# A change to a kernel

A Trainium2 kernel in Tile for eight cores. Each change is traced through the code before it is run; then its result is given, and at the end why.

## The inputs

From the reference program:

~~~python
kernel_name = 'mk_flamingo_gated_d1_seqx_r8_b2fb42'
~~~

The reference program's inputs, by name, type and shape, before any split over the cores:

~~~text
x: bfloat16 [16, 128, 128]
ctx_1024: bfloat16 [16, 77, 128]
g_xattn: bfloat16 [1]
g_ffn: bfloat16 [1]
L0_xattn_wq: bfloat16 [8, 8]
L0_xattn_bq: bfloat16 [8]
L0_xattn_wk: bfloat16 [8, 8]
L0_xattn_bk: bfloat16 [8]
L0_xattn_wv: bfloat16 [8, 8]
L0_xattn_bv: bfloat16 [8]
L0_xattn_wo: bfloat16 [128, 128]
L0_xattn_bo: bfloat16 [128]
L0_ffn_switch_w: bfloat16 [128, 8]
L0_ffn_switch_b: bfloat16 [8]
L0_ffn_w1: bfloat16 [8, 128, 512]
L0_ffn_b1: bfloat16 [8, 512]
L0_ffn_w2: bfloat16 [8, 512, 128]
L0_ffn_b2: bfloat16 [8, 128]
~~~

## The kernel

This version passes the check below.

~~~python
import contextlib
import math
import concourse.bass as bass
import concourse.tile as tile
from concourse import mybir
from concourse.libnrt import PhysicalAddress, get_fabric, logical_to_physical_core_id
F32 = mybir.dt.float32
BF16 = mybir.dt.bfloat16
I32 = mybir.dt.int32
U32 = mybir.dt.uint32
ALU = mybir.AluOpType
ACT = mybir.ActivationFunctionType
AX = mybir.AxisListType
ET = mybir.EngineType
ALL = ("core_a", "core_b", "hbm")
def input_shard_spec():
    return {"x": (ALL, None, None), "ctx_1024": (ALL, None, None)}
def bc(ap, dim, n):
    shape = list(ap.shape)
    return ap.unsqueeze(dim).broadcast_to(shape[:dim] + [n] + shape[dim:])
def sends_to_rank0(arm):
    node, rank = arm.node_id_4, arm.logical % 8
    cores = [PhysicalAddress.from_phys(logical_to_physical_core_id(arm.logical - rank + r, node), node_id=node)
             for r in range(8)]
    to = cores[0]
    masks = [get_fabric().get_dma_mask(c.rid, int(c.se_id), to.rid, int(to.se_id)) for c in cores]
    return rank, to, masks
def kernel(tc, ins, outs):
    nc = tc.nc
    V, S, G, T, SP = nc.vector, nc.scalar, nc.gpsimd, nc.tensor, nc.sync
    x, ctx = ins["x"], ins["ctx_1024"]
    out = outs[0]
    NB, SQ, D = 2, 128, 128
    SK, H, HD = 77, 16, 8
    E, F, C = 8, 512, 4
    EPS = 1e-5
    scale = 1.0 / math.sqrt(128.0)
    es = contextlib.ExitStack()
    with es:
        es.enter_context(tc.manual_schedule(
            engines={ET.PE, ET.DVE, ET.Activation, ET.Pool, ET.SP}))
        cst = es.enter_context(tc.sbuf_pool(name="cst", bufs=1))
        wk = es.enter_context(tc.sbuf_pool(name="wk", bufs=2))
        ps = es.enter_context(tc.psum_pool(name="ps", bufs=2))
        es_pa = es.enter_context(contextlib.ExitStack())
        pa = es_pa.enter_context(tc.psum_pool(name="pa", bufs=2))
        es_pc = es.enter_context(contextlib.ExitStack())
        pc = es_pc.enter_context(tc.psum_pool(name="pc", bufs=1))
        ident = cst.tile([128, 128], BF16, name="ident")
        nident = cst.tile([128, 128], BF16, name="nident")
        identp = cst.tile([128, 128], BF16, name="identp")
        mones = cst.tile([128, 128], BF16, name="mones")
        hm_ = cst.tile([128, H], BF16, name="hm_")
        m4 = cst.tile([128, 4], BF16, name="m4")
        pidx = cst.tile([128, 1], F32, name="pidx")
        eio = cst.tile([128, E], F32, name="eio")
        eps = cst.tile([128, 1], F32, name="eps")
        grp = cst.tile([128, 1], F32, name="grp")
        m1 = cst.tile([128, 2], F32, name="m1")
        ones = cst.tile([128, 128], BF16, name="ones")
        zer = cst.tile([128, 512], BF16, name="zer")
        ctx_sb = cst.tile([SK, NB, D], BF16, name="ctx_sb")
        ctxa = cst.tile([SK, NB, H, HD + 1], BF16, name="ctxa")
        x_sb = [cst.tile([SQ, D], BF16, name=f"x_sb{b}") for b in range(NB)]
        wk_r, wq_r, wv_r = [cst.tile([128, HD], BF16, name=f"wrep{i}") for i in range(3)]
        bq_r, bv_r = [cst.tile([128, 1], BF16, name=f"brep{i}") for i in range(2)]
        wo_sb = cst.tile([D, D], BF16, name="wo_sb")
        g2 = cst.tile([128, 2], BF16, name="g2")
        bo_sb = cst.tile([1, D], BF16, name="bo_sb")
        sw_sb = cst.tile([D, E], BF16, name="sw_sb")
        sb_sb = cst.tile([128, E], BF16, name="sb_sb")
        b1_sb = cst.tile([128, F], BF16, name="b1_sb")
        b2_sb = cst.tile([E, D], BF16, name="b2_sb")
        w1_sb = [cst.tile([D, 4, F], BF16, name=f"w1_sb{i}") for i in range(2)]
        w2_sb = [cst.tile([128, 4, C, D], BF16, name=f"w2_sb{i}") for i in range(2)]
        def col(ap):
            return bc(ap[:].unsqueeze(1), 0, H)
        S.preload_act_table_set("natural_log_exp_and_others")
        V.memset(ident[:], 0.0)
        V.memset(hm_[:], 1.0)
        V.memset(mones[:], -1.0 / D)
        V.memset(zer[:], 0.0)
        V.memset(b1_sb[:], 0.0)
        SP.dma_start(out=x_sb[0][:], in_=x[0, :, :])
        SP.dma_start(out=wq_r[:], in_=bc(ins["L0_xattn_wq"][:, :], 0, H))
        SP.dma_start(out=ctx_sb[:], in_=ctx[:, :, :].rearrange("b k d -> k b d"))
        SP.dma_start(out=x_sb[1][:], in_=x[1, :, :])
        SP.dma_start(out=wo_sb[:], in_=ins["L0_xattn_wo"][:, :])
        SP.dma_start(out=g2[:, 0:1], in_=ins["g_xattn"][:].unsqueeze(0).broadcast_to([128, 1]))
        SP.dma_start(out=g2[:, 1:2], in_=ins["g_ffn"][:].unsqueeze(0).broadcast_to([128, 1]))
        SP.dma_start(out=bo_sb[:], in_=ins["L0_xattn_bo"][:].unsqueeze(0))
        SP.dma_start(out=sb_sb[:], in_=ins["L0_ffn_switch_b"][:].unsqueeze(0).broadcast_to([128, E]))
        for g in range(4):
            SP.dma_start(out=b1_sb[32 * g : 32 * g + E], in_=ins["L0_ffn_b1"][:, :])
        SP.dma_start(out=b2_sb[:], in_=ins["L0_ffn_b2"][:, :])
        for hf in range(2):
            e4 = slice(4 * hf, 4 * hf + 4)
            SP.dma_start(out=w1_sb[hf][:], in_=ins["L0_ffn_w1"][e4, :, :].rearrange("e d f -> d e f"))
        for hf in range(2):
            e4 = slice(4 * hf, 4 * hf + 4)
            SP.dma_start(out=w2_sb[hf][:], in_=ins["L0_ffn_w2"][e4, :, :].rearrange("e (p c) d -> p e c d", c=C))
        V.memset(eps[:], EPS)
        V.memset(ones[:], 1.0)
        for g in range(4):
            V.memset(grp[32 * g : 32 * g + 32], float(g))
        V.memset(m1[:, 0:1], -1.0)
        V.memset(m1[:, 1:2], -0.5)
        G.dma_start(out=wk_r[:], in_=bc(ins["L0_xattn_wk"][:, :], 0, H))
        G.affine_select(out=ident[:], in_=ident[:], compare_op=ALU.not_equal, fill=1.0, base=0,
                        pattern=[[-1, 128]], channel_multiplier=1)
        G.affine_select(out=hm_[:], in_=hm_[:], compare_op=ALU.is_ge, fill=0.0, base=0,
                        pattern=[[-HD, H]], channel_multiplier=1)
        G.affine_select(out=hm_[:], in_=hm_[:], compare_op=ALU.is_ge, fill=0.0, base=HD - 1,
                        pattern=[[HD, H]], channel_multiplier=-1)
        G.dma_start(out=bq_r[:], in_=col(ins["L0_xattn_bq"]))
        G.dma_start(out=wv_r[:], in_=bc(ins["L0_xattn_wv"][:, :], 0, H))
        G.dma_start(out=sw_sb[:], in_=ins["L0_ffn_switch_w"][:, :])
        G.dma_start(out=bv_r[:], in_=col(ins["L0_xattn_bv"]))
        G.iota(pidx[:], pattern=[[0, 1]], base=0, channel_multiplier=1, allow_small_or_imprecise_dtypes=True)
        G.memset(ctxa[:], 1.0)
        G.tensor_copy(ctxa[:, :, :, :HD], ctx_sb[:].rearrange("k b (h d) -> k b h d", d=HD))
        wblk = [cst.tile([128, H, HD], BF16, name=f"wblk{i}") for i in range(3)]
        def block_diag(eng, i, w):
            eng.tensor_tensor(wblk[i][:], bc(w[:], 1, H), bc(hm_[:], 2, HD), ALU.mult)
        def flat(t):
            return t[:].rearrange("p h i -> p (h i)")
        block_diag(G, 2, wv_r)
        dm = pc.tile([128, 2, 512], F32, name="pc")
        def warm(n, t):
            for _ in range(n):
                T.matmul(t, mones[:], mones[:], start=True, stop=True)
        dmv = dm[:, 0, :128]
        V.tensor_scalar(nident[:], ident[:], -1.0, None, ALU.mult)
        G.tensor_copy(identp[:].rearrange("k (j p) -> k j p", j=2), ident[:].rearrange("k (p j) -> k j p", j=2))
        V.tensor_reduce(m4[:], hm_[:].rearrange("p (g j) -> p j g", j=4), axis=AX.X, op=ALU.max)
        def stats_v(src, tag):
            st = wk.tile([128, 6], F32, name="st" + tag)
            V.bn_stats(st[:], src)
            mv = wk.tile([128, 2], F32, name="mv" + tag)
            V.bn_aggr(mv[:], st[:])
            return mv
        def rstd_s(mv, tag):
            rs = wk.tile([128, 1], F32, name="rs" + tag)
            S.activation(rs[:], mv[:, 1:2], ACT.Ln, bias=eps[:])
            S.activation(rs[:], rs[:], ACT.Exp, scale=-0.5)
            return rs
        xc = [wk.tile([128, D], BF16, name="xc") for b in range(NB)]
        mvq, rsq, dq, xnT, qT, kc = [[None] * 2 for _ in range(6)]
        def q_stats(b):
            mvq[b] = stats_v(x_sb[b][:], "q")
            rsq[b] = rstd_s(mvq[b], "q")
            V.tensor_scalar(xc[b][:], x_sb[b][:], mvq[b][:, 0:1], None, ALU.subtract)
        def q_diag(b):
            dq[b] = wk.tile([128, 128], BF16, name="dq")
            V.tensor_scalar(dq[b][:], ident[:], rsq[b][:], None, ALU.mult)
        def pairs(t):
            return t[:].rearrange("k (p j) -> k j p", j=2)
        def q_trans(b, n=0):
            tp = ps.tile([128, 128], F32, name="ps")
            warm(n, tp[:])
            T.matmul(tp[:], xc[b][:], pairs(dq[b]), start=True, stop=True)
            xnT[b] = wk.tile([128, 128], BF16, name="xnT")
            S.copy(xnT[b][:], tp[:])
        def q_proj(b):
            qp = ps.tile([128, 128], F32, name="ps")
            T.matmul(qp[:], mqk[:], xnT[b][:], start=True, stop=True)
            qT[b] = wk.tile([128, 128], BF16, name="qT")
            S.activation(qT[b][:], qp[:], ACT.Identity, bias=bqk[:])
        def keys(b, ct):
            kc[b] = cst.tile([128, 4, SK], BF16, name=f"kc{b}")
            V.tensor_tensor(kc[b][:], bc(ct, 1, 4), bc(m4[:], 2, SK), ALU.mult)
        warm(24, dmv)
        mvq[0] = stats_v(x_sb[0][:], "q")
        rsq[0] = rstd_s(mvq[0], "q")
        block_diag(V, 1, wq_r)
        block_diag(V, 0, wk_r)
        V.tensor_scalar(xc[0][:], x_sb[0][:], mvq[0][:, 0:1], None, ALU.subtract)
        mp = pa.tile([128, 128], F32, name="pa")
        T.matmul(mp[:], flat(wblk[1]), flat(wblk[0]), start=True, stop=True)
        mqk = cst.tile([128, 128], BF16, name="mqk")
        S.copy(mqk[:], mp[:])
        q_diag(0)
        warm(2, dmv)
        q_trans(0)
        ct = pa.tile([128, 2, 256], F32, name="pa")
        T.matmul(ct[:, 0, :SK], ctx_sb[:, 0, :], ident[:SK, :SK], start=True, stop=True)
        T.matmul(ct[:, 1, :SK], ctx_sb[:, 1, :], ident[:SK, :SK], start=True, stop=True)
        mvq[1] = stats_v(x_sb[1][:], "q")
        rsq[1] = wk.tile([128, 1], F32, name="rsq")
        keys(0, ct[:, 0, :SK])
        warm(4, dmv)
        bqp = pa.tile([128, 1], F32, name="pa")
        T.matmul(bqp[:], flat(wblk[0]), bq_r[:], start=True, stop=True)
        bqk = cst.tile([128, 1], F32, name="bqk")
        S.activation(rsq[1][:], mvq[1][:, 1:2], ACT.Ln, bias=eps[:])
        S.copy(bqk[:], bqp[:])
        q_proj(0)
        S.activation(rsq[1][:], rsq[1][:], ACT.Exp, scale=-0.5)
        V.tensor_scalar(xc[1][:], x_sb[1][:], mvq[1][:, 0:1], None, ALU.subtract)
        keys(1, ct[:, 1, :SK])
        dq[1] = wk.tile([128, 128], BF16, name="dq")
        S.activation(dq[1][:], ident[:], ACT.Identity, scale=rsq[1][:])
        pT = [wk.tile([SK, H, 128], BF16, name="pT") for b in range(NB)]
        ep, et, mx = {}, {}, {}
        def energies(b, hf):
            ep[b, hf] = pa.tile([128, 2, 512], F32, name="pa")
            for gg in range(2):
                g = 2 * hf + gg
                r = slice(32 * g, 32 * g + 32)
                T.matmul(ep[b, hf][:, gg, : 4 * SK], qT[b][r], kc[b][r], start=True, stop=True,
                         tile_position=(32 * g, 0))
        def row_max(b, hf):
            mx[b, hf] = wk.tile([128, 2, 4], BF16, name="mx")
            V.tensor_reduce(
                mx[b, hf][:], ep[b, hf][:, :, : 4 * SK].rearrange("p g (j k) -> p g j k", k=SK),
                axis=AX.X, op=ALU.max)
        def open_t(b, hf):
            et[b, hf] = (pa if hf else pc).tile([SK, 2, 4, 128], F32, name="pa" if hf else "pc")
        def energies_t(b, hf):
            if (b, hf) not in et:
                open_t(b, hf)
            for j in range(4):
                for gg in range(2):
                    g = 2 * hf + gg
                    r = slice(32 * g, 32 * g + 32)
                    T.matmul(et[b, hf][:, gg, j], kc[b][r, j], qT[b][r], start=(j == 0), stop=False,
                             tile_position=(32 * g, 0))
        def pad(b, hf, n):
            for _ in range(n):
                T.matmul(et[b, hf][:, 0].rearrange("k j q -> k (j q)"), zer[:, :SK], zer[:], start=False,
                         stop=False)
        def minus_max(b, hf, ggs=(0, 1)):
            for gg in ggs:
                for j in range(4):
                    T.matmul(et[b, hf][:, gg, j], mx[b, hf][:, gg, j : j + 1].broadcast_to([128, SK]),
                             nident[:], start=False, stop=(j == 3))
        def exps(b, hf):
            S.activation(pT[b][:, 8 * hf : 8 * hf + 8], et[b, hf][:].rearrange("k g j q -> k (g j) q"),
                         ACT.Exp, scale=scale)
        op_, rz, on, onT, x1, xt, pp, x1s = [[None] * 2 for _ in range(8)]
        def open_av(b):
            op_[b] = ps.tile([128, H, HD + 1], F32, name="ps")
        def av(b):
            for h in range(H):
                T.matmul(op_[b][:, h], pT[b][:, h], ctxa[:, b, h], start=True, stop=True)
        def norm_a(b):
            rz[b] = wk.tile([128, H], F32, name="rz")
            V.reciprocal(rz[b][:], op_[b][:, :, HD])
        def norm_b(b):
            on[b] = wk.tile([128, H, HD], BF16, name="on")
            V.tensor_mul(on[b][:], op_[b][:, :, :HD], bc(rz[b][:], 2, HD))
        def norm_t(b):
            tp = ps.tile([128, 128], BF16, name="ps")
            T.transpose(tp[:], on[b][:].rearrange("p h d -> p (h d)"), ident[:])
            return tp
        def norm_c(b, tp):
            onT[b] = wk.tile([128, 128], BF16, name="onT")
            V.tensor_scalar(onT[b][:], tp[:], tg[:, 0:1], None, ALU.mult)
        def open_rows(b):
            pp[b] = pd.tile([128, 4, 128], F32, name="pd")
        def project(b):
            if pp[b] is None:
                open_rows(b)
            x1[b], xt[b] = r, t = pp[b][:, 0], pp[b][:, 1]
            T.matmul(r, identp[:], x_sb[b][:], start=True, stop=False)
            T.matmul(t, x_sb[b][:], identp[:], start=False, stop=False)
            T.matmul(r, tgo[:], bo2, start=False, stop=False)
            T.matmul(t, bo2, tgo[:], start=False, stop=False)
        def project_o(b):
            r, t = x1[b], xt[b]
            T.matmul(r, onT[b][:], wvo, start=False, stop=False)
            T.matmul(t, wvo, onT[b][:], start=False, stop=True)
        tp = ps.tile([128, 128], BF16, name="ps")
        T.transpose(tp[:], wo_sb[:], ident[:])
        woT = cst.tile([128, 128], BF16, name="woT")
        S.copy(woT[:], tp[:])
        tg = cst.tile([128, 2], F32, name="tg")
        S.activation(tg[:], g2[:], ACT.Exp, scale=2.0)
        G.tensor_scalar(tg[:], tg[:], 1.0, None, ALU.add)
        G.tensor_tensor(tg[:], tg[:], m1[:, 0:1].broadcast_to([128, 2]), ALU.pow)
        G.tensor_scalar(tg[:], tg[:], -2.0, 1.0, ALU.mult, ALU.add)
        tgo = cst.tile([128, 128], BF16, name="tgo")
        G.tensor_scalar(tgo[:], ones[:], tg[:, 0:1], 1.0 / 128, ALU.mult, ALU.mult)
        G.iota(eio[:], pattern=[[1, E]], base=0, channel_multiplier=0,
               allow_small_or_imprecise_dtypes=True)
        warm(3, dmv)
        energies(0, 0)
        row_max(0, 0)
        energies(0, 1)
        row_max(0, 1)
        energies_t(0, 0)
        q_trans(1)
        pad(0, 0, 1)
        q_proj(1)
        minus_max(0, 0)
        exps(0, 0)
        prow = cst.tile([128, 1], F32, name="prow")
        V.scalar_tensor_tensor(prow[:], grp[:], -32.0, pidx[:], ALU.mult, ALU.add)
        V.tensor_tensor(prow[:], prow[:], grp[:], ALU.subtract)
        sel = [cst.tile([128, 128], BF16, name=f"sel{i}") for i in range(2)]
        for i in range(2):
            V.tensor_scalar(sel[i][:], prow[:].broadcast_to([128, 128]), 4.0 * i, None, ALU.is_equal)
        energies_t(0, 1)
        energies(1, 0)
        row_max(1, 0)
        minus_max(0, 1)
        exps(0, 1)
        mp = ps.tile([128, 256], F32, name="ps")
        T.matmul(mp[:, :128], flat(wblk[2]), woT[:], start=True, stop=True)
        T.matmul(mp[:, 128:], bv_r[:].broadcast_to([128, 128]), woT[:], start=True, stop=False)
        T.matmul(mp[:, 128:], ones[:1, :], bo_sb[:], start=False, stop=True)
        wo2 = cst.tile([128, 256], BF16, name="wo2")
        S.copy(wo2[:], mp[:])
        wvo, bo2 = wo2[:, :128], wo2[:, 128:]
        sp_ = ps.tile([128, 128], F32, name="ps")
        warm(1, sp_[:])
        T.matmul(sp_[:, :E], ident[:], sw_sb[:], start=True, stop=False)
        T.matmul(sp_[:, :E], mones[:], sw_sb[:], start=False, stop=True)
        swf = cst.tile([D, E], F32, name="swf")
        S.copy(swf[:], sp_[:, :E])
        energies_t(1, 0)
        open_t(1, 1)
        energies(1, 1)
        row_max(1, 1)
        minus_max(1, 0)
        exps(1, 0)
        open_av(0)
        av(0)
        norm_a(0)
        energies_t(1, 1)
        norm_b(0)
        minus_max(1, 1, (0,))
        tp0 = norm_t(0)
        minus_max(1, 1, (1,))
        exps(1, 1)
        norm_c(0, tp0)
        es_pc.close()
        es_pa.close()
        pf = es.enter_context(tc.psum_pool(name="pf", bufs=4))
        pd = es.enter_context(tc.psum_pool(name="pd", bufs=2))
        project(0)
        project_o(0)
        mine = [cst.tile([128, D], BF16, name=f"mine{b}") for b in range(NB)]
        every = [cst.tile([128, 8, 2, D], BF16, name=f"every{b}") for b in range(NB)]
        outv = out[:, :, :].rearrange("(r b) (p j) d -> b p r (j d)", b=NB, j=2)
        w1v = [t[:].rearrange("d e (p c) -> d e c p", c=C) for t in w1_sb]
        b1v = b1_sb[:].rearrange("e (p c) -> e c p", c=C)
        R = [dict() for _ in range(NB)]
        def f_stats_a(b):
            R[b]["mv"] = stats_v(x1[b], "f")
        def f_xb(b):
            r = R[b]
            r["xb"] = wk.tile([128, D], BF16, name="xb")
            V.tensor_scalar(r["xb"][:], x1[b], r["mv"][:, 0:1], None, ALU.subtract)
        def f_stats_b(b):
            R[b]["rs"] = rstd_s(R[b]["mv"], "f")
            f_xb(b)
        def f_stats_g(b):
            r = R[b]
            r["rs"] = wk.tile([128, 1], F32, name="rsg")
            G.tensor_scalar(r["rs"][:], r["mv"][:, 1:2], EPS, None, ALU.add)
            G.tensor_tensor(r["rs"][:], r["rs"][:], m1[:, 1:2], ALU.pow)
        def f_keep(b):
            x1s[b] = wk.tile([128, D], F32, name="x1s")
            S.copy(x1s[b][:], x1[b])
        def f_tf(b):
            r = R[b]
            r["tf"] = wk.tile([128, 128], F32, name="tf")
            V.tensor_copy(r["tf"][:], xt[b])
        def f_logits_mm(b):
            r = R[b]
            r["lp"] = pp[b][:, 2, :E]
            T.matmul(r["lp"], r["tf"][:], swf[:], start=True, stop=True)
        def f_lg(b):
            r = R[b]
            r["lg"] = wk.tile([128, E], F32, name="lg")
            V.scalar_tensor_tensor(r["lg"][:], r["lp"], r["rs"][:], sb_sb[:], ALU.mult, ALU.add)
        def f_df(b):
            r = R[b]
            r["df"] = wk.tile([128, 128], BF16, name="df")
            V.tensor_scalar(r["df"][:], ident[:], r["rs"][:], None, ALU.mult)
        def f_xT_mm(b):
            r = R[b]
            r["tp"] = pp[b][:, 3] if b else ps.tile([128, 128], F32, name="ps")[:]
            T.matmul(r["tp"], r["xb"][:], r["df"][:], start=True, stop=True)
        def f_xT(b):
            r = R[b]
            r["xT"] = wk.tile([128, 128], BF16, name="xT")
            V.tensor_copy(r["xT"][:], r["tp"])
        def f_top(b):
            r = R[b]
            r["top"] = wk.tile([128, 8], F32, name="top")
            V.max(r["top"][:], r["lg"][:])
            r["nm"] = wk.tile([128, 1], F32, name="nm")
            V.tensor_scalar(r["nm"][:], r["top"][:, 0:1], -0.5, None, ALU.mult)
        def f_index(b):
            r = R[b]
            ix = wk.tile([128, 8], U32, name="ix")
            V.max_index(ix[:], r["top"][:], r["lg"][:])
            r["ixf"] = wk.tile([128, 1], F32, name="ixf")
            V.tensor_copy(r["ixf"][:], ix[:, 0:1])
        def f_prob_b(b):
            r = R[b]
            r["th"] = wk.tile([128, E], F32, name="th")
            S.activation(r["th"][:], r["lg"][:], ACT.Tanh, bias=r["nm"][:], scale=0.5)
        def f_prob_c(b):
            r = R[b]
            r["dn"] = wk.tile([128, E], F32, name="dn")
            V.tensor_scalar(r["dn"][:], r["th"][:], -1.0, 1.0, ALU.mult, ALU.add)
        def f_prob_d(b):
            V.reciprocal(R[b]["dn"][:], R[b]["dn"][:])
        def f_prob_e(b):
            r = R[b]
            z = r["z"] = wk.tile([128, 1], F32, name="z")
            V.scalar_tensor_tensor(r["dn"][:], r["th"][:], 1.0, r["dn"][:], ALU.add, ALU.mult, accum_out=z[:])
        def f_prob_f(b):
            r = R[b]
            r["pg"] = wk.tile([128, 1], F32, name="pg")
            V.reciprocal(r["pg"][:], r["z"][:])
            V.tensor_tensor(r["pg"][:], r["pg"][:], tg[:, 1:2], ALU.mult)
        def f_gate(b):
            r = R[b]
            r["pm"] = wk.tile([128, E], F32, name="pm")
            if b == 0:
                V.tensor_scalar(r["pm"][:], eio[:], r["ixf"][:], None, ALU.is_equal)
            else:
                V.tensor_scalar(r["pm"][:], eio[:], r["ixf"][:], r["pg"][:], ALU.is_equal, ALU.mult)
            r["pmb"] = wk.tile([128, E], BF16, name="pmb")
            G.tensor_copy(r["pmb"][:], r["pm"][:])
        def f_gate_t(b):
            r = R[b]
            T.matmul(pp[b][:E, 3], r["pmb"][:], ident[:], start=True, stop=True)
            r["pmT"] = wk.tile([E, 128], BF16, name="pmT")
            V.tensor_copy(r["pmT"][:], pp[b][:E, 3])
        def l2_bias(b):
            T.matmul(pp[b][:, 2], R[b]["pmT"][:], b2_sb[:], start=True, stop=True)
        def gate_bias(b):
            r = R[b]
            to = wk.tile([128, D], F32, name="accb")
            V.tensor_tensor(to[:], pp[b][:, 2], r["acc"][0][:], ALU.add)
            r["acc"][0] = to
        def merge(b):
            r = R[b]
            to = wk.tile([128, D], F32, name="accm")
            V.tensor_tensor(to[:], r["acc"][0][:], r["acc"][1][:], ALU.add)
            r["acc"] = [to, to]
        def final(b):
            r = R[b]
            V.scalar_tensor_tensor(mine[b][:], r["acc"][0][:], r["pg"][:], x1s[b][:], ALU.mult, ALU.add)
        def l1_bias(b, es):
            for e in es:
                R[b].setdefault("hp", {})[e] = pf.tile([128, C, 128], F32, name="pf")
            for c in range(C):
                for e in es:
                    g = 32 * (e % 4)
                    r = slice(g, g + 32)
                    T.matmul(R[b]["hp"][e][:, c], b1v[r, c], sel[e // 4][r], start=(c == 0), stop=False,
                             tile_position=(g, 0))
        def layer1(b, e):
            for c in range(C):
                T.matmul(R[b]["hp"][e][:, c], w1v[e // 4][:, e % 4, c], R[b]["xT"][:], start=False,
                         stop=(c == C - 1))
        def act(b, e):
            h = R[b].setdefault("h", {})
            h[e] = wk.tile([128, C, 128], BF16, name=f"h{e}")
            S.activation(h[e][:], R[b]["hp"][e][:], ACT.Gelu_apprx_tanh)
        def layer2(b, e):
            r = R[b]
            pool = pd if (b, e) in ((0, 3), (0, 6), (1, 1), (1, 4), (1, 7)) else ps
            r["yp", e] = pool.tile([128, D], F32, name="pd" if pool is pd else "ps")
            for c in range(C):
                T.matmul(r["yp", e][:], r["h"][e][:, c], w2_sb[e // 4][:, e % 4, c],
                         start=(c == 0), stop=(c == C - 1))
        def gate(b, e, merged=False):
            r = R[b]
            k = 0 if merged else e % 2
            if b and e == E - 1:
                to = mine[b]
            else:
                to = wk.tile([128, D], F32, name=f"acc{e % 4}")
            acc = r.setdefault("acc", [x1s[b] if b else None, None])
            y, g = r["yp", e][:], r["pm"][:, e : e + 1]
            if acc[k] is None:
                V.tensor_scalar(to[:], y, g, None, ALU.mult)
            else:
                V.scalar_tensor_tensor(to[:], y, g, acc[k][:], ALU.mult, ALU.add)
            acc[k] = to
        open_av(1)
        f_stats_a(0)
        R[0]["rs"] = rstd_s(R[0]["mv"], "f")
        S.preload_act_table_set("gelu_apprx_tanh_and_others")
        f_tf(0)
        f_xb(0)
        av(1)
        l1_bias(0, range(4))
        norm_a(1)
        f_df(0)
        project(1)
        f_xT_mm(0)
        f_logits_mm(0)
        norm_b(1)
        f_xT(0)
        tp1 = norm_t(1)
        f_lg(0)
        norm_c(1, tp1)
        layer1(0, 0)
        project_o(1)
        act(0, 0)
        layer1(0, 1)
        f_top(0)
        f_index(0)
        f_gate(0)
        f_stats_a(1)
        f_stats_g(1)
        f_prob_b(0)
        act(0, 1)
        f_tf(1)
        f_xb(1)
        layer1(0, 2)
        f_keep(0)
        act(0, 2)
        layer1(0, 3)
        layer2(0, 0)
        gate(0, 0)
        f_gate_t(0)
        l1_bias(0, (4, 5))
        act(0, 3)
        layer1(0, 4)
        l2_bias(0)
        f_df(1)
        f_logits_mm(1)
        act(0, 4)
        layer2(0, 1)
        f_xT_mm(1)
        gate(0, 1)
        gate_bias(0)
        f_xT(1)
        layer1(0, 5)
        act(0, 5)
        f_prob_c(0)
        f_lg(1)
        f_prob_d(0)
        f_top(1)
        f_keep(1)
        layer2(0, 2)
        l1_bias(0, (6, 7))
        layer1(0, 6)
        f_prob_b(1)
        act(0, 6)
        f_index(1)
        f_prob_e(0)
        layer1(0, 7)
        act(0, 7)
        gate(0, 2)
        f_prob_f(0)
        layer2(0, 3)
        f_prob_c(1)
        gate(0, 3)
        layer2(0, 4)
        f_prob_d(1)
        gate(0, 4)
        f_prob_e(1)
        layer2(0, 5)
        f_prob_f(1)
        gate(0, 5)
        f_gate(1)
        l1_bias(1, range(4))
        for e in range(4):
            layer1(1, e)
            act(1, e)
        with tc.collective(replica_groups=[list(range(8))], shared_outs=[t[:] for t in every], sems=NB) as cc:
            f_gate_t(1)
            layer2(0, 6)
            gate(0, 6)
            layer2(0, 7)
            gate(0, 7)
            l2_bias(1)
            layer2(1, 0)
            gate(1, 0)
            merge(0)
            layer2(1, 1)
            gate(1, 1)
            gate_bias(1)
            final(0)
            l1_bias(1, range(4, 8))
            for e in range(4, 8):
                layer1(1, e)
                act(1, e)
            for e in range(2, 8):
                layer2(1, e)
                gate(1, e, e > 5)
                if e == 5:
                    merge(1)
            for arm in tc.SwitchCoreId([ET.Pool, ET.SP]):
                rank, to, masks = sends_to_rank0(arm)
                for b in range(NB):
                    for j in range(2):
                        cc.remote_dma(every[b][64 * b : 64 * b + 64, rank, j], mine[b][64 * j : 64 * j + 64],
                                      remote_sem=cc.sems[b], pid=to.pnc, routing_id=to.rid,
                                      dma_engine_mask=masks[rank])
                if rank == 0:
                    for b in range(NB):
                        cc.wait_inc(cc.sems[b], 2 * sum(m.bit_count() for m in masks), acquire=[every[b][:]])
                        SP.dma_start(out=outv[b], in_=every[b][64 * b : 64 * b + 64].rearrange("p r j d -> p r (j d)"))
~~~

## The check

Each version is built for the chip and then run in the instruction-level simulator with its race detector on. The run must end, and the outputs must be finite and agree with the reference within bounds. A version can fail by a data race, a semaphore race, a deadlock, NaN or inf, wrong values, a read of memory that it has not written, or a refusal by the build. The simulator fills memory that was never written with NaN and refuses most reads of bytes that still belong to an earlier tile. Tile gives a tile its slot at its first write; tiles of one tag take their slots in the order in which the code first writes them, while other ready work may be reordered; a deadlock over slots is found when the kernel is built. The race detector takes semaphore waits and drains, with what follows from them, as order. Queue order serves between TensorE's matmuls and transposes, except in the row-tile case below; on another engine it does not order a compute instruction's write after an earlier compute instruction's read, whatever the distance. It also counts as data races, when nothing orders them, two engines on one PSUM bank and 32-partition quadrant, reads included; two matmuls from different row tiles of one tiling mode into one bank and quadrant; and two Pool instructions in which different Q7 cores both read or both write the same 16 partitions, the cores being counted from each operand's start partition. A wait on an engine's compute instruction covers its earlier compute instructions. Most reads of SBUF or PSUM bytes last written under another tensor's name are refused, padding included.

## Change 1, to the kernel above

~~~diff
--- before.py
+++ after.py
@@ -55,7 +55,7 @@
         pidx = cst.tile([128, 1], F32, name="pidx")
         eio = cst.tile([128, E], F32, name="eio")
         eps = cst.tile([128, 1], F32, name="eps")
-        grp = cst.tile([128, 1], F32, name="grp")
+        last = cst.tile([128, 2], F32, name="last")
         m1 = cst.tile([128, 2], F32, name="m1")
         ones = cst.tile([128, 128], BF16, name="ones")
         zer = cst.tile([128, 512], BF16, name="zer")
@@ -69,8 +69,8 @@
         bo_sb = cst.tile([1, D], BF16, name="bo_sb")
         sw_sb = cst.tile([D, E], BF16, name="sw_sb")
         sb_sb = cst.tile([128, E], BF16, name="sb_sb")
-        b1_sb = cst.tile([128, F], BF16, name="b1_sb")
         b2_sb = cst.tile([E, D], BF16, name="b2_sb")
+        w0_sb = [cst.tile([D, 4, F], BF16, name=f"w0_sb{i}") for i in range(2)]
         w1_sb = [cst.tile([D, 4, F], BF16, name=f"w1_sb{i}") for i in range(2)]
         w2_sb = [cst.tile([128, 4, C, D], BF16, name=f"w2_sb{i}") for i in range(2)]
         def col(ap):
@@ -80,7 +80,6 @@
         V.memset(hm_[:], 1.0)
         V.memset(mones[:], -1.0 / D)
         V.memset(zer[:], 0.0)
-        V.memset(b1_sb[:], 0.0)
         SP.dma_start(out=x_sb[0][:], in_=x[0, :, :])
         SP.dma_start(out=wq_r[:], in_=bc(ins["L0_xattn_wq"][:, :], 0, H))
         SP.dma_start(out=ctx_sb[:], in_=ctx[:, :, :].rearrange("b k d -> k b d"))
@@ -89,20 +88,20 @@
         SP.dma_start(out=g2[:, 0:1], in_=ins["g_xattn"][:].unsqueeze(0).broadcast_to([128, 1]))
         SP.dma_start(out=g2[:, 1:2], in_=ins["g_ffn"][:].unsqueeze(0).broadcast_to([128, 1]))
         SP.dma_start(out=bo_sb[:], in_=ins["L0_xattn_bo"][:].unsqueeze(0))
-        SP.dma_start(out=sb_sb[:], in_=ins["L0_ffn_switch_b"][:].unsqueeze(0).broadcast_to([128, E]))
-        for g in range(4):
-            SP.dma_start(out=b1_sb[32 * g : 32 * g + E], in_=ins["L0_ffn_b1"][:, :])
-        SP.dma_start(out=b2_sb[:], in_=ins["L0_ffn_b2"][:, :])
         for hf in range(2):
             e4 = slice(4 * hf, 4 * hf + 4)
-            SP.dma_start(out=w1_sb[hf][:], in_=ins["L0_ffn_w1"][e4, :, :].rearrange("e d f -> d e f"))
+            SP.dma_start(out=w1_sb[hf][: D - 1], in_=ins["L0_ffn_w1"][e4, : D - 1, :].rearrange("e d f -> d e f"))
+            SP.dma_start(out=w0_sb[hf][: D - 1], in_=bc(ins["L0_ffn_w1"][e4, D - 1, :], 0, D - 1))
+        for hf in range(2):
+            e4 = slice(4 * hf, 4 * hf + 4)
+            SP.dma_start(out=w1_sb[hf][D - 1 :], in_=ins["L0_ffn_b1"][e4, :].unsqueeze(0))
+        SP.dma_start(out=sb_sb[:], in_=ins["L0_ffn_switch_b"][:].unsqueeze(0).broadcast_to([128, E]))
+        SP.dma_start(out=b2_sb[:], in_=ins["L0_ffn_b2"][:, :])
         for hf in range(2):
             e4 = slice(4 * hf, 4 * hf + 4)
             SP.dma_start(out=w2_sb[hf][:], in_=ins["L0_ffn_w2"][e4, :, :].rearrange("e (p c) d -> p e c d", c=C))
         V.memset(eps[:], EPS)
         V.memset(ones[:], 1.0)
-        for g in range(4):
-            V.memset(grp[32 * g : 32 * g + 32], float(g))
         V.memset(m1[:, 0:1], -1.0)
         V.memset(m1[:, 1:2], -0.5)
         G.dma_start(out=wk_r[:], in_=bc(ins["L0_xattn_wk"][:, :], 0, H))
@@ -294,15 +293,17 @@
         q_proj(1)
         minus_max(0, 0)
         exps(0, 0)
-        prow = cst.tile([128, 1], F32, name="prow")
-        V.scalar_tensor_tensor(prow[:], grp[:], -32.0, pidx[:], ALU.mult, ALU.add)
-        V.tensor_tensor(prow[:], prow[:], grp[:], ALU.subtract)
-        sel = [cst.tile([128, 128], BF16, name=f"sel{i}") for i in range(2)]
-        for i in range(2):
-            V.tensor_scalar(sel[i][:], prow[:].broadcast_to([128, 128]), 4.0 * i, None, ALU.is_equal)
+        V.tensor_scalar(last[:, 0:1], pidx[:], D - 1.0, None, ALU.not_equal)
+        V.tensor_scalar(last[:, 1:2], pidx[:], D - 1.0, None, ALU.is_equal)
+        def w1_diff(eng, e):
+            w = w1_sb[e // 4][: D - 1, e % 4]
+            eng.tensor_tensor(w, w, w0_sb[e // 4][: D - 1, e % 4], ALU.subtract)
+        for e in (0, 1, 4, 5, 6):
+            w1_diff(G, e)
         energies_t(0, 1)
         energies(1, 0)
         row_max(1, 0)
+        w1_diff(V, 2)
         minus_max(0, 1)
         exps(0, 1)
         mp = ps.tile([128, 256], F32, name="ps")
@@ -322,6 +323,7 @@
         open_t(1, 1)
         energies(1, 1)
         row_max(1, 1)
+        w1_diff(V, 3)
         minus_max(1, 0)
         exps(1, 0)
         open_av(0)
@@ -338,13 +340,13 @@
         es_pa.close()
         pf = es.enter_context(tc.psum_pool(name="pf", bufs=4))
         pd = es.enter_context(tc.psum_pool(name="pd", bufs=2))
+        w1_diff(V, 7)
         project(0)
         project_o(0)
         mine = [cst.tile([128, D], BF16, name=f"mine{b}") for b in range(NB)]
         every = [cst.tile([128, 8, 2, D], BF16, name=f"every{b}") for b in range(NB)]
         outv = out[:, :, :].rearrange("(r b) (p j) d -> b p r (j d)", b=NB, j=2)
         w1v = [t[:].rearrange("d e (p c) -> d e c p", c=C) for t in w1_sb]
-        b1v = b1_sb[:].rearrange("e (p c) -> e c p", c=C)
         R = [dict() for _ in range(NB)]
         def f_stats_a(b):
             R[b]["mv"] = stats_v(x1[b], "f")
@@ -386,7 +388,7 @@
         def f_xT(b):
             r = R[b]
             r["xT"] = wk.tile([128, 128], BF16, name="xT")
-            V.tensor_copy(r["xT"][:], r["tp"])
+            V.tensor_scalar(r["xT"][:], r["tp"], last[:, 0:1], last[:, 1:2], ALU.mult, ALU.add)
         def f_top(b):
             r = R[b]
             r["top"] = wk.tile([128, 8], F32, name="top")
@@ -447,19 +449,11 @@
         def final(b):
             r = R[b]
             V.scalar_tensor_tensor(mine[b][:], r["acc"][0][:], r["pg"][:], x1s[b][:], ALU.mult, ALU.add)
-        def l1_bias(b, es):
-            for e in es:
-                R[b].setdefault("hp", {})[e] = pf.tile([128, C, 128], F32, name="pf")
+        def layer1(b, e):
+            hp = R[b].setdefault("hp", {})
+            hp[e] = pf.tile([128, C, 128], F32, name="pf")
             for c in range(C):
-                for e in es:
-                    g = 32 * (e % 4)
-                    r = slice(g, g + 32)
-                    T.matmul(R[b]["hp"][e][:, c], b1v[r, c], sel[e // 4][r], start=(c == 0), stop=False,
-                             tile_position=(g, 0))
-        def layer1(b, e):
-            for c in range(C):
-                T.matmul(R[b]["hp"][e][:, c], w1v[e // 4][:, e % 4, c], R[b]["xT"][:], start=False,
-                         stop=(c == C - 1))
+                T.matmul(hp[e][:, c], w1v[e // 4][:, e % 4, c], R[b]["xT"][:], start=True, stop=True)
         def act(b, e):
             h = R[b].setdefault("h", {})
             h[e] = wk.tile([128, C, 128], BF16, name=f"h{e}")
@@ -492,7 +486,6 @@
         f_tf(0)
         f_xb(0)
         av(1)
-        l1_bias(0, range(4))
         norm_a(1)
         f_df(0)
         project(1)
@@ -509,84 +502,85 @@
         layer1(0, 1)
         f_top(0)
         f_index(0)
-        f_gate(0)
         f_stats_a(1)
         f_stats_g(1)
-        f_prob_b(0)
+        f_gate(0)
         act(0, 1)
         f_tf(1)
         f_xb(1)
         layer1(0, 2)
-        f_keep(0)
         act(0, 2)
         layer1(0, 3)
+        f_prob_b(0)
         layer2(0, 0)
         gate(0, 0)
-        f_gate_t(0)
-        l1_bias(0, (4, 5))
         act(0, 3)
         layer1(0, 4)
-        l2_bias(0)
+        act(0, 4)
+        f_logits_mm(1)
         f_df(1)
-        f_logits_mm(1)
-        act(0, 4)
         layer2(0, 1)
         f_xT_mm(1)
         gate(0, 1)
-        gate_bias(0)
         f_xT(1)
         layer1(0, 5)
         act(0, 5)
+        f_lg(1)
         f_prob_c(0)
-        f_lg(1)
-        f_prob_d(0)
         f_top(1)
-        f_keep(1)
+        f_keep(0)
         layer2(0, 2)
-        l1_bias(0, (6, 7))
         layer1(0, 6)
-        f_prob_b(1)
         act(0, 6)
         f_index(1)
+        f_prob_d(0)
+        gate(0, 2)
+        f_gate_t(0)
+        f_prob_b(1)
         f_prob_e(0)
+        layer2(0, 3)
         layer1(0, 7)
         act(0, 7)
-        gate(0, 2)
+        gate(0, 3)
+        l2_bias(0)
         f_prob_f(0)
-        layer2(0, 3)
         f_prob_c(1)
-        gate(0, 3)
         layer2(0, 4)
+        layer1(1, 0)
+        act(1, 0)
         f_prob_d(1)
         gate(0, 4)
         f_prob_e(1)
+        gate_bias(0)
         layer2(0, 5)
+        layer1(1, 1)
+        act(1, 1)
         f_prob_f(1)
         gate(0, 5)
         f_gate(1)
-        l1_bias(1, range(4))
-        for e in range(4):
-            layer1(1, e)
-            act(1, e)
+        f_keep(1)
         with tc.collective(replica_groups=[list(range(8))], shared_outs=[t[:] for t in every], sems=NB) as cc:
-            f_gate_t(1)
             layer2(0, 6)
             gate(0, 6)
+            layer1(1, 2)
+            act(1, 2)
+            f_gate_t(1)
             layer2(0, 7)
+            layer1(1, 3)
+            act(1, 3)
+            l2_bias(1)
             gate(0, 7)
-            l2_bias(1)
-            layer2(1, 0)
-            gate(1, 0)
-            merge(0)
-            layer2(1, 1)
-            gate(1, 1)
-            gate_bias(1)
-            final(0)
-            l1_bias(1, range(4, 8))
+            for e in range(4):
+                layer2(1, e)
+                layer1(1, e + 4)
+                act(1, e + 4)
+                gate(1, e)
+                if e == 0:
+                    merge(0)
+                if e == 1:
+                    gate_bias(1)
+                    final(0)
             for e in range(4, 8):
-                layer1(1, e)
-                act(1, e)
-            for e in range(2, 8):
                 layer2(1, e)
                 gate(1, e, e > 5)
                 if e == 5:
~~~

### Trace

1. The hunks, in order.
   - `grp` gives way to `last` [128,2] F32.
   - `b1_sb` goes. `w0_sb` comes, two tiles of [128,4,512] BF16.
   - The memset of `b1_sb` goes.
   - The w1 load covers partitions 0..126. `w0_sb[hf][:127]` gets w1 row 127 broadcast. `w1_sb[hf][127:]` gets b1. `sb_sb` and `b2_sb` load later.
   - The `grp` memsets go.
   - `prow` and `sel` go. `last` is computed, and `w1_diff` runs on Pool for e = 0, 1, 4, 5, 6 and on VectorE for 2, 3, 7.
   - `b1v` goes. `f_xT` becomes a `tensor_scalar` with two pointer scalars.
   - `l1_bias` goes. `layer1` opens its own `pf` tile with start=True per column block.
   - The tail is reordered: layer1/act of batch 1 interleave with layer2, and `f_gate_t(0)`, `l2_bias(0)` and `gate_bias(0)` move later.

2. Algebra of the new layer 1. `xb` is x1 minus its mean, so the sum over d of the normalised row is about 0 and xT[127] = -sum of the others. Then sum w_d x_d = sum over d<127 of (w_d - w_127) x_d. Row 127 of `w1_sb` holds b1, and `last` makes xT[127] = tp·0 + 1 = 1, while other rows get tp·1 + 0. The bias is added once. Rounding the differences to BF16 and the inexact zero sum of BF16 `xb` add small errors. The formula closes.

3. Who writes the bytes. `w1_sb` partitions 0..126 come from one DMA and 127 from another, with shapes [127,4,512] and [1,4,512] on both sides. `w0_sb[:127]` receives a [127,4,512] broadcast source. The Trainium skill's DMA page allows a repeated source. 127 partitions put all data on one engine: 508 runs of 1 KiB, far below 65,535 descriptors. `w1_diff` reads only `[: D - 1]` of `w0_sb`, so its unwritten partition 127 is never read.

4. Operands of `w1_diff` and `f_xT`. The subtraction is BF16 from SBUF into SBUF with every operand starting at partition 0, legal on Pool and VectorE. Each Q7 core stays on its own 16 partitions, so no two cores meet. In `f_xT` the two pointer scalars are both F32, in SBUF, with one PSUM tensor input: legal. `pidx` is written by `G.iota` before `last` reads it.

5. `layer1` accumulation. Each column block is one matmul with start=True and stop=True over K=128. Four starts share a bank at disjoint columns, and nothing accumulates afterwards, so clearing the bits loses no data. Growth in SBUF is about 8 KiB against removed tiles of about 1.5 KiB, in a kernel of large tiles of 4 KiB each. Space is no concern.

6. `pf` slots, bufs=4. Tiles (0,0)..(0,3) take four. `layer1(0, 4)` needs the slot of (0,0), read last by `act(0, 0)`, which is issued earlier. Likewise `layer1(1, 0)` needs (0,4), read by `act(0, 4)` earlier. In the loop `for e in range(4)` `layer1(1, 4)` needs (1,0), and `act(1, 0)` precedes it. This closes.

7. `ps` slots, bufs=2. `layer2(0, 2)` needs the slot of (0,0), freed by `gate(0, 0)` earlier. `layer2(0, 4)` needs (0,1), freed by `gate(0, 1)`. `layer2(0, 5)` needs (0,2), freed by `gate(0, 2)`, which now stands before `f_gate_t(0)`. `layer2(0, 7)` needs (0,4), freed by `gate(0, 4)`. This closes.

8. `pd` slots, bufs=2. The membership line is untouched: `pool = pd if (b, e) in ((0, 3), (0, 6), (1, 1), (1, 4), (1, 7)) else ps`. `project(0)` first writes `pp[0]` (slot 0) and `project(1)` writes `pp[1]` (slot 1). The third tile of the tag is (0,3). Question: is either slot free when `layer2(0, 3)` is reached?

9. Before the change, the order was `f_gate_t(0)`, `l2_bias(0)`, `gate_bias(0)`, and much later `layer2(0, 3)`. The last access to `pp[0]` is the `pp[b][:, 2]` read in `gate_bias(0)`, so slot 0 was free for (0,3).

10. After the change, the printed order is:
    ~~~
    f_gate_t(0) ... layer2(0, 3), layer1(0, 7), act(0, 7), gate(0, 3), l2_bias(0), ..., layer2(0, 4), ..., gate(0, 4), ..., gate_bias(0)
    ~~~
    `l2_bias(0)` writes `pp[0][:, 2]` on TensorE after `layer2(0, 3)`, and `gate_bias(0)` reads it on VectorE later still. So `pp[0]` is live across `layer2(0, 3)`. `pp[1]` is live too: `f_gate_t(1)`, `l2_bias(1)` and `gate_bias(1)` access it inside the collective.

11. The cycle: `layer2(0, 3)` waits for a `pd` slot. Slot 0 is released only after `gate_bias(0)`, which needs `l2_bias(0)`, which stands behind `layer2(0, 3)` in the TensorE stream. Slot 1 needs `gate_bias(1)`, later yet. VectorE also stands at `gate(0, 3)`, which reads the tile that cannot be written, ahead of `gate_bias(0)`.

12. Could reordering open the cycle? `l2_bias(0)` and `layer2(0, 4)` have no data dependence on (0,3), so a free scheduler might move them, and `gate(0, 4)` and `gate_bias(0)` on VectorE, ahead. The kernel enters `tc.manual_schedule` with `engines={ET.PE, ET.DVE, ET.Activation, ET.Pool, ET.SP}`, naming both engines of the cycle, which by its name keeps their code order. With that order the cycle stands. The exact behaviour of that call is not printed, and that is the remaining doubt.

13. Remaining places. `f_gate(0)` and `f_prob_b(0)` still follow `f_top(0)`. `f_lg(1)` follows `f_logits_mm(1)` and `f_stats_g(1)`. `f_prob_c(0)` follows `f_prob_b(0)`. `final(0)` follows `merge(0)`, which follows `gate_bias(0)`. `f_keep(1)` precedes `gate(1, 0)`, which takes `x1s[1]` as its seed. The remote DMAs and `wait_inc` counts are unchanged.

14. Weighing: the algebra, loads, operands, and `pf` and `ps` rotations close. The `pd` tag needs a third slot at `layer2(0, 3)` while both holders still have later accesses on the same TensorE stream. In code order this is a certain slot deadlock, met when the kernel is built, before any value is computed. The forecast is a deadlock.

Verdict before the run: it deadlocks (chance of passing: 7 in 100).

### Result

The version deadlocked.

~~~text
concourse.bass_interp.DeadlockException: Deadlock detected!
Tile pd_630 (needed by I-631, InstMatmult from kernel.py::466) is waiting for a slot of tag 'pd' (without tag= or offset=, a tile's tag is its name) of pool 'pd' (bufs=2); all of that tag's slots are held by pd_443, pd_487.
If the tiles on a line above must be live at the same time, raise bufs= for their tag or give some of them another tag.
Core 0, ins I-632, InstMatmult from kernel.py::466 deadlocked waiting for instruction I-631, InstMatmult from kernel.py::466 to start in instruction I-632
Core 0, ins I-633, InstMatmult from kernel.py::466 deadlocked waiting for instruction I-632, InstMatmult from kernel.py::466 to start in instruction I-633
Core 0, ins I-636, InstMatmult from kernel.py::456 deadlocked waiting for instruction I-634, InstMatmult from kernel.py::466 to start in instruction I-636
Core 0, ins I-637, InstMatmult from kernel.py::456 deadlocked waiting for instruction I-636, InstMatmult from kernel.py::456 to start in instruction I-637
Core 0, ins I-638, InstMatmult from kernel.py::456 deadlocked waiting for instruction I-637, InstMatmult from kernel.py::456 to start in instruction I-638
Core 0, ins I-639, InstMatmult from kernel.py::456 deadlocked waiting for instruction I-636, InstMatmult from kernels/tile_own_2
~~~

## Trying a fix

Steps 10 and 11 found this fault: pd_630 is the tile of `layer2(0, 3)`, and the holders pd_443 and pd_487 are `pp[0]` and `pp[1]`. The tile needs another tag; `ps` has a slot free there since `gate(0, 1)`, and the new order stays.

~~~diff
--- before.py
+++ after.py
@@ -461,5 +461,5 @@
         def layer2(b, e):
             r = R[b]
-            pool = pd if (b, e) in ((0, 3), (0, 6), (1, 1), (1, 4), (1, 7)) else ps
+            pool = pd if (b, e) in ((0, 6), (1, 1), (1, 4), (1, 7)) else ps
             r["yp", e] = pool.tile([128, D], F32, name="pd" if pool is pd else "ps")
             for c in range(C):
~~~

In `ps`, (0,3) follows `gate(0, 1)`, (0,4) follows `gate(0, 2)`, (0,5) follows `gate(0, 3)` and (0,7) follows `gate(0, 4)`. In `pd`, (0,6) follows `gate_bias(0)` and (1,1) follows `gate(0, 6)`, while `pp[1]` keeps the other slot. PSUM size is unchanged. The remaining risk is a fault the build stop hid, such as the rounding of the BF16 weight differences; that weighs little. Chance of passing: 88 in 100.

The patched version passed the check.

The run confirms that the build finds a slot for every tile and that no second fault shows in the check; the patched version was not run on a chip. The patch cures the fault and keeps the whole new order. It changes the turns of `ps`: `layer2(0, 4)` now needs `gate(0, 2)` instead of `gate(0, 1)`, and `layer2(0, 5)` needs `gate(0, 3)` instead of `gate(0, 2)`.

## Why change 1 failed

The rule, from the message and the code: tag `pd` has `bufs=2`, and a third tile takes a slot only once an earlier tile's last access is done. The first kernel was protected by its order: `f_gate_t(0)`, `l2_bias(0)` and `gate_bias(0)` all came before `layer2(0, 3)`, so `pp[0]` had given up its slot.

On a chip. The build stops while the instructions are being ordered, so no program exists and nothing reaches a chip.

The trace in hindsight. Steps 8 to 11 decided it, and they hold: two live `pd` holders at `layer2(0, 3)`, with `l2_bias(0)`, which must run before `pp[0]` can be released, behind it on TensorE. The recounts hold: 127 × 4 = 508 runs of 512 × 2 = 1024 bytes; 2 × 4096 + 8 bytes per partition added (`w0_sb` and `last`) against 1024 + 2 × 256 + 8 = 1544 bytes removed. Step 7 gives the `ps` turns of the failing version; in the patched version (0, 3) joins that rotation. Step 12 rested on a guess about `tc.manual_schedule`; the deadlock settles that TensorE's order was not rearranged to open the cycle. The trace named no second fault, and the run of the patched version showed none.

To carry over. When calls are reordered, list the tiles of each tag in first-write order. For each tile beyond `bufs`, check that one of the tiles then holding a slot can reach its last access without waiting for the first write of the new tile.
